# A change to a kernel

A Trainium2 kernel in Tile. Each change is traced through the code before it is run; then its result is given, and at the end why.

## The inputs

The reference program's inputs, by name, type and shape:

~~~text
x: float32 [4, 64, 256, 256]
L0_conv_c1_w: float32 [64, 64, 3, 3]
L0_conv_c1_b: float32 [64]
L0_conv_c2_w: float32 [128, 64]
L0_conv_c2_b: float32 [128]
L0_conv_sh_w: float32 [64, 1, 1, 3]
L0_conv_sh_b: float32 [64]
L0_conv_sv_w: float32 [64, 1, 3, 1]
L0_conv_sv_b: float32 [64]
L0_conv_gate_w: float32 [3, 64]
L0_conv_e0_w1: float32 [2, 64]
L0_conv_e0_b1: float32 [2]
L0_conv_e0_w2: float32 [2, 64]
L0_conv_e0_b2: float32 [2]
L0_conv_e0_w3: float32 [64, 2]
L0_conv_e0_b3: float32 [64]
L0_conv_e1_w1: float32 [4, 64]
L0_conv_e1_b1: float32 [4]
L0_conv_e1_w2: float32 [4, 64]
L0_conv_e1_b2: float32 [4]
L0_conv_e1_w3: float32 [64, 4]
L0_conv_e1_b3: float32 [64]
L0_conv_e2_w1: float32 [8, 64]
L0_conv_e2_b1: float32 [8]
L0_conv_e2_w2: float32 [8, 64]
L0_conv_e2_b2: float32 [8]
L0_conv_e2_w3: float32 [64, 8]
L0_conv_e2_b3: float32 [64]
L0_conv_proj_w: float32 [64, 64]
L0_conv_proj_b: float32 [64]
L1_conv_w1: float32 [64, 64, 3, 3]
L1_conv_b1: float32 [64]
L1_conv_gamma1: float32 [64]
L1_conv_beta1: float32 [64]
L1_conv_w2: float32 [64, 64, 3, 3]
L1_conv_b2: float32 [64]
L1_conv_gamma2: float32 [64]
L1_conv_beta2: float32 [64]
~~~

## The kernel

This version passes the check below.

~~~python
from collections import defaultdict
from contextlib import ExitStack
from itertools import zip_longest
import concourse.bass as bass
import concourse.tile as tile
from concourse import bass_isa, mybir
from concourse._compat import with_exitstack
F32 = mybir.dt.float32
F32R = mybir.dt.float32r
AF = mybir.ActivationFunctionType
ALU = mybir.AluOpType
AX = mybir.AxisListType
PSUM = bass.MemoryType.PSUM
DRAM = bass.MemoryType.DRAM
B, C, H, W = 4, 64, 256, 256
P = 128
NPAIR = H // 2
NSKEW = NPAIR + 1
PW = W + 2
GP = 2
GF = GP * W
NG = NPAIR // GP
NOCT = NG // 2
CG = 4
CPAIR = CG * GP
NCH = NG // CG
LOWS = (2, 4, 8)
NLOW = sum(LOWS)
GN_EPS = 1e-5
BN_EPS = 1e-5
KEEP = 14
QMAX = 127.0
ROUND = 12582912.0
@with_exitstack
def conv_preact_kernel(ctx: ExitStack, tc: tile.TileContext, io, col128, colset, col64):
    nc = tc.nc
    x_s = io["x"].rearrange("b c (two r) w -> b (c two) (r w)", two=2)
    out_v = io["out"].rearrange("b c (r two) w -> b two c r w", two=2)
    const = ctx.enter_context(tc.tile_pool(name="const", bufs=1))
    stat = ctx.enter_context(tc.tile_pool(name="stat", bufs=2))
    ring = ctx.enter_context(tc.tile_pool(name="ring", bufs=3))
    psum = ctx.enter_context(tc.tile_pool(name="psum", bufs=1, space=PSUM))
    dram = ctx.enter_context(tc.tile_pool(name="dram", bufs=1, space=DRAM))
    BANKS = {"c": 2, "a": 2, "p": 1, "k": 1, "o": 2}
    def bank(tag, name):
        return psum.tile([P, GP, W], F32, tag=tag, name=name, bufs=BANKS[tag])
    t1_d = [dram.tile([P, NPAIR, W], F32, name=f"t1_d{b}") for b in range(B)]
    y_d = [dram.tile([P, NPAIR, W], F32, name=f"y_d{b}") for b in range(B)]
    y_v = [t.rearrange("(slot c) (q half) w -> half slot c q w", slot=2, half=2) for t in y_d]
    h1_d = [dram.tile([P, NSKEW, W], F32, name=f"h1_d{b}") for b in range(B)]
    h2_d = [dram.tile([P, NPAIR, W], F32, name=f"h2_d{b}") for b in range(B)]
    def flat(t):
        return t.rearrange("p a b -> p (a b)")
    def chunk_in(name):
        return ring.tile([P, CPAIR + 2, PW], F32, tag="in", name=name)
    def dense_in(name, n):
        return flat(chunk_in(name))[:, 0 : n * W].rearrange("p (a b) -> p a b", b=W)
    layers = ExitStack()
    def split_tiles(pool, name):
        tiles = [
            [pool.tile([P, CPAIR + 1, PW], F32R, name=f"half_{name}{i}{j}", bufs=1) for j in range(2)]
            for i in range(2)
        ]
        for t in (*tiles[0], *tiles[1]):
            nc.gpsimd.memset(t.bitcast(F32)[:, :, 0 : PW : PW - 1], 0.0)
        return tiles
    halves = split_tiles(layers.enter_context(tc.tile_pool(name="halves1", bufs=1)), "1")
    work = layers.enter_context(tc.tile_pool(name="work", bufs=2))
    def chunk_out(name, tag, bufs):
        return work.tile([P, CPAIR, W], F32, tag=tag, name=name, bufs=bufs)
    low = work.tile([P, NG // 4, GF], F32, name="low", bufs=1)
    plan = defaultdict(list)
    def at(step, order, call, *args):
        plan[step, order].append((call, args))
    eps = const.tile([P, 1], F32, name="eps")
    nc.vector.memset(eps, GN_EPS)
    eps_bn = const.tile([P, 1], F32, name="eps_bn")
    nc.vector.memset(eps_bn, BN_EPS)
    ones = const.tile([P, P], F32, name="ones")
    nc.vector.memset(ones, 1.0)
    zeros = const.tile([P, PW], F32, name="zeros")
    nc.vector.memset(zeros, 0.0)
    m128 = const.tile([P, io["m128"].shape[1]], F32, name="m128")
    def c128(name):
        return m128[:, col128[name][0] : col128[name][1]]
    def conv_weights(w):
        return w.rearrange("p (k m o) -> p k m o", k=3, m=2)
    def column(name, n=1):
        return const.tile([P, n], F32, name=name)
    av = const.tile([P, 3, C], F32, name="av")
    sv_sum, sh_sum, sh_bias, tap_bias = (column(n) for n in ("sv_sum", "sh_sum", "sh_bias", "tap_bias"))
    end, ends = column("end", 2), column("ends", 2)
    outer = const.tile([P, W], F32, name="outer")
    wk = const.tile([P, 2, 2, 32], F32, name="wk")
    both = const.tile([P, P], F32, name="both")
    k_bias = column("k_bias")
    pw3 = const.tile([P, C], F32, name="pw3")
    pb3 = column("pb3", 3)
    wq = {n: const.tile([P, 6 * P], F32R, name=f"{n}_q") for n in ("w1", "w2")}
    w_scale = {n: column(f"scale_{n}") for n in ("w1", "w2")}
    sh = c128("sh")
    def weights():
        mset_t = chunk_out("mset", "o", 3)
        mset = flat(mset_t)[:, 0 : io["mset"].shape[1]]
        nc.sync.dma_start(mset, io["mset"])
        m64_t = chunk_out("m64", "o", 3)
        m64 = flat(m64_t)[0:C, 0 : io["m64"].shape[1]]
        nc.sync.dma_start(m64, io["m64"])
        def cset(name):
            return mset[:, colset[name][0] : colset[name][1]]
        def c64(name):
            return m64[:, col64[name][0] : col64[name][1]]
        nc.vector.tensor_tensor(flat(av), cset("c2_a"), cset("sv"), ALU.mult)
        nc.vector.tensor_reduce(sv_sum, c128("sv"), AX.X, ALU.add)
        nc.vector.tensor_reduce(sh_sum, sh, AX.X, ALU.add)
        nc.vector.tensor_scalar(sh_bias, sh_sum, c128("c2_ba"), c128("sh_b"), ALU.mult, ALU.add)
        nc.vector.tensor_scalar(tap_bias, sv_sum, sh_bias, c128("sv_b"), ALU.mult, ALU.add)
        for i in range(2):
            nc.vector.tensor_scalar(end[:, i : i + 1], sh[:, 2 * i : 2 * i + 1], c128("c2_ba"), None, ALU.mult)
        nc.vector.tensor_scalar(ends, end, sv_sum, None, ALU.mult)
        nc.vector.tensor_scalar(outer, zeros[:, 0:W], sh_bias, None, ALU.add)
        nc.vector.tensor_tensor(outer[:, 0 : W : W - 1], outer[:, 0 : W : W - 1], end, ALU.subtract)
        nc.vector.tensor_scalar(outer, outer, c128("sv_outer"), None, ALU.mult)
        nc.vector.memset(wk, 0.0)
        ps = bank("k", "ps_wk")
        nc.tensor.matmul(ps[:, 0, 0:NLOW], c64("c2_k"), c64("w2_t")[:, 0:NLOW], start=True, stop=True)
        for s in range(2):
            half = slice(s * C, s * C + C)
            for i in range(2):
                nc.vector.tensor_copy(wk[half, s, i, 16 * i : 16 * i + NLOW], ps[half, 0, 0:NLOW])
        nc.vector.memset(both, 0.0)
        ps = bank("p", "ps_kb")
        nc.tensor.matmul(ps[:, 0, 0:1], c64("w2_t"), c64("c2_bk"), start=True, stop=True)
        nc.vector.tensor_tensor(k_bias, ps[:, 0, 0:1], c128("e_b2"), ALU.add)
        ps = bank("o", "ps_pw3")
        nc.tensor.matmul(ps[:, 0, 0:C], c64("w3"), c64("proj_t")[:, 0:C], start=True, stop=True)
        nc.vector.tensor_copy(pw3, ps[:, 0, 0:C])
        ps = bank("o", "ps_pb3")
        nc.tensor.matmul(ps[:, 0, 0:3], c64("proj_t"), c64("b3"), start=True, stop=True)
        nc.vector.tensor_copy(pb3, ps[:, 0, 0:3])
        for name in ("w1", "w2"):
            w = cset(name)
            top = stat.tile([P, 1], F32, tag="s1", name=f"top_{name}")
            nc.vector.tensor_reduce(top, w, AX.X, ALU.max, apply_absolute_value=True)
            top_all = stat.tile([P, 1], F32, tag="s2", name=f"top_all_{name}")
            nc.gpsimd.partition_all_reduce(top_all, top, P, bass_isa.ReduceOp.max)
            scale = w_scale[name]
            nc.vector.tensor_scalar(scale, top_all, 1.0 / QMAX, None, ALU.mult)
            inv = stat.tile([P, 1], F32, tag="s3", name=f"inv_{name}")
            nc.vector.reciprocal(inv, scale)
            nc.vector.tensor_scalar(w, w, inv, ROUND, ALU.mult, ALU.add)
            nc.vector.tensor_scalar(w, w, ROUND, None, ALU.subtract)
            nc.vector.tensor_scalar(wq[name], w, QMAX, -QMAX, ALU.min, ALU.max)
    def combine(mv, n, avg, eps_t, out, name):
        mean = out[:, 0:1]
        ps = bank("k", f"ps_m_{name}")
        nc.tensor.matmul(ps[:, 0, 0:n], avg, mv[:, :, 0], start=True, stop=True)
        nc.vector.tensor_reduce(mean, ps[:, 0, 0:n], AX.X, ALU.add)
        nc.vector.tensor_scalar(mean, mean, 1.0 / n, None, ALU.mult)
        d = stat.tile([P, n], F32, tag="cd", name=f"d_{name}")
        nc.vector.tensor_scalar(d, mv[:, :, 0], mean, None, ALU.subtract)
        nc.vector.tensor_tensor(d, d, d, ALU.mult)
        nc.vector.tensor_tensor(d, d, mv[:, :, 1], ALU.add)
        ps = bank("p", f"ps_v_{name}")
        nc.tensor.matmul(ps[:, 0, 0:n], avg, d, start=True, stop=True)
        var = stat.tile([P, 1], F32, tag="cv", name=f"var_{name}")
        nc.vector.tensor_reduce(var, ps[:, 0, 0:n], AX.X, ALU.add)
        nc.scalar.activation(var, var, AF.Sqrt, bias=eps_t, scale=1.0 / n)
        nc.vector.reciprocal(out[:, 1:2], var)
    def group_norm(st, avg, out, name):
        mv = stat.tile([P, 1, 2], F32, tag="mv", name=f"mv_{name}")
        nc.vector.bn_aggr(mv[:, 0, :], flat(st))
        combine(mv, 1, avg, eps, out, name)
    def convolve(ps, w, tiles, i, n, matrices=(0, 1)):
        w = conv_weights(w)
        terms = [(kx, m, t) for m in matrices for kx in range(3) for t in tiles]
        for j, (kx, m, t) in enumerate(terms):
            nc.tensor.matmul(
                ps[:, 0:n, :],
                w[:, kx, m, :],
                t[:, i + m : i + m + n, kx : kx + W],
                start=(j == 0),
                stop=(j == len(terms) - 1),
            )
    def prepare(halves, y, k, a=0, e=CPAIR + 1):
        upper, lower = (t[:, a:e, 1 : 1 + W] for t in halves[k % 2])
        nc.scalar.activation(upper, y[:, a:e, :], AF.Copy)
        nc.vector.tensor_tensor(lower, y[:, a:e, :], upper.bitcast(F32), ALU.subtract)
    gn1, gn2, c1s, c1_bias = {}, {}, {}, {}
    bn1 = const.tile([P, B, 2], F32, name="bn1")
    bn2 = const.tile([P, B, 2], F32, name="bn2")
    st_x, x_in = {}, {}
    def stats_load(b, k, tag, bufs):
        x_in[b, k] = chunk_out(f"xs_in_{b}_{k}", tag, bufs)
        nc.sync.dma_start(flat(x_in[b, k]), x_s[b][:, k * CPAIR * W : (k + 1) * CPAIR * W])
    def stats_group(b, g):
        if g == 0:
            st_x[b] = stat.tile([P, NG, 6], F32, tag="st_x", name=f"st_x{b}")
        t = x_in[b, g // CG]
        i = g % CG * GP
        nc.vector.bn_stats(st_x[b][:, g, :], t[:, i : i + GP, :])
    def stats_end(b):
        own = stat.tile([P, 2], F32, tag="gx", name=f"gx_{b}")
        group_norm(st_x.pop(b), c128("avgx"), own, f"x{b}")
        gn1[b] = stat.tile([P, 2], F32, tag="gn1", name=f"gn1_{b}")
        ps = bank("k", f"ps_gx_{b}")
        nc.tensor.matmul(ps[:, 0, 0:2], c128("from_x"), own, start=True, stop=True)
        nc.vector.tensor_copy(gn1[b], ps[:, 0, 0:2])
        c1s[b] = stat.tile([P, 3, 3, C], F32, tag="c1s", name=f"c1s_{b}")
        nc.vector.tensor_scalar(
            c1s[b].rearrange("p a b c -> p (a b c)"), c128("c1"), gn1[b][:, 1:2], None, ALU.mult
        )
        for half in (slice(0, C), slice(C, P)):
            nc.vector.tensor_reduce(both[half, half], c1s[b][half].rearrange("p a b c -> p c (a b)"), AX.X, ALU.add)
        ps = bank("p", f"ps_cb_{b}")
        nc.tensor.matmul(ps[:, 0, 0:1], both, gn1[b][:, 0:1], start=True, stop=True)
        c1_bias[b] = stat.tile([P, 1], F32, tag="c1b", name=f"c1b_{b}")
        nc.vector.tensor_tensor(c1_bias[b], c128("c1_b"), ps[:, 0, 0:1], ALU.subtract)
    xs_of, hs, xss, k_sb, pooled, open_c, open_a = {}, {}, {}, {}, {}, {}, {}
    queued = mybir.DependencyInfo(mybir.DependencyClass.NoSync, mybir.DependencyReason.DATA)
    finished = mybir.DependencyInfo(mybir.DependencyClass.Sync, mybir.DependencyReason.DATA)
    tick = column("tick")
    phase, between, done = [], [], []
    def depend(ins, others, how):
        for i in others:
            tc.add_manual_dep(ins.ins, i.ins.name, how, reason="bank change")
    def divide(ins):
        if phase:
            last = phase.pop()
            depend(last, phase, queued)
            phase.clear()
            depend(ins, [last], queued)
            done[:] = [nc.gpsimd.memset(tick, 0.0)]
            depend(done[0], [last], finished)
        between[:] = [ins]
    def quarter(ps, out_half, in_half, w, rhs, at_out, **flags):
        o, i = (slice(h * C, h * C + C) for h in (out_half, in_half))
        ins = nc.tensor.matmul(ps[o, at_out[0] : at_out[1], :], w[i], rhs[i], **flags)
        if phase:
            depend(ins, phase[:1], queued)
        else:
            depend(ins, between, queued)
            depend(ins, done, finished)
        phase.append(ins)
    def rounds(*lists):
        for calls in zip_longest(*lists):
            for call in calls:
                if call:
                    quarter(*call[0], **call[1])
    def front_load(b, k):
        x = xs_of[b, k] = chunk_in(f"x_{b}_{k}")
        for half, slot, first in ((0, 1, 0), (0, 2, 1), (1, 0, -1), (1, 1, 2)):
            row, last = 2 * k * CPAIR + first, min(2 * (k + 1) * CPAIR, H - 1)
            if row < 0:
                row, slot = row + 4, slot + 2
            n = (last - row) // 4 + 1
            if slot == 0 or (half, slot) == (0, 1) or n > CG:
                n = min(n, CG + 1)
            else:
                n = min(n, CG)
            nc.sync.dma_start(
                x[half * C : half * C + C, slot : slot + 2 * n - 1 : 2, 1 : 1 + W],
                io["x"][b][:, row : row + 4 * n - 3 : 4, :],
            )
    def front_pad(b, k):
        x, mean = xs_of[b, k], gn1[b][:, 0:1]
        edges = zeros[:, 0 : 2 * CPAIR + 4].rearrange("p (a b) -> p a b", b=2)
        nc.gpsimd.tensor_scalar(x[:, :, 0 : PW : PW - 1], edges, mean, None, ALU.add)
        if k == 0:
            nc.gpsimd.tensor_scalar(x[C:P, 0, :], zeros[C:P], mean[C:P], None, ALU.add)
        if k == NCH - 1:
            nc.gpsimd.tensor_scalar(x[0:C, CPAIR + 1, :], zeros[0:C], mean[0:C], None, ALU.add)
    def conv_tile(b, n, t, in_half, first, last):
        ps, x = open_c[n, t], xs_of[b, n // 2]
        base = 4 * (n % 2) + 1
        if in_half == t:
            terms = ([(1, base), (2, base + 1)], [(0, base), (1, base + 1)])
        elif t == 0:
            terms = ([(0, base - 1)], [(2, base)])
        else:
            terms = ([(0, base + 1)], [(2, base + 2)])
        lists = []
        for out_half in range(2):
            calls = [(ky, kx, slot) for ky, slot in terms[out_half] for kx in range(3)]
            lists.append(
                [
                    (
                        (ps, out_half, in_half, c1s[b][:, ky, kx, :], x[:, slot : slot + 3 : 2, kx : kx + W], (0, GP)),
                        dict(start=(first and i == 0), stop=(last and i == len(calls) - 1)),
                    )
                    for i, (ky, kx, slot) in enumerate(calls)
                ]
            )
        return lists
    def front_conv_a(b, n):
        if n == 0:
            pooled[b] = stat.tile([P, NG], F32, tag="pooled", name=f"pooled_{b}")
        for t in range(2):
            open_c[n, t] = bank("c", f"ps_c_{b}_{n}_{t}")
        rounds(*conv_tile(b, n, 0, 0, True, False), *conv_tile(b, n, 1, 1, True, False))
    def front_conv_b(b, n):
        rounds(*conv_tile(b, n, 1, 0, False, True), *conv_tile(b, n, 0, 1, False, True))
        for t in range(2):
            h = hs[b, n, t] = work.tile([P, GP, W], F32, tag=f"h{t}", name=f"h_{b}_{n}_{t}", bufs=5)
            nc.scalar.activation(flat(h), flat(open_c.pop((n, t))), AF.Gelu, bias=c1_bias[b])
    def taps_lists(b, n, slot, in_half, first, last):
        ps = open_a[n, slot]
        own = [(hs[b, n, t], (0, GP), 0) for t in range(2)]
        above = [(hs[b, n - 1, 1], (0, 1), 1)] if n > 0 else []
        above += [(hs[b, n, 1], (1, 2), 0)]
        below = [(hs[b, n, 0], (0, 1), 1)]
        below += [(hs[b, n + 1, 0], (1, 2), 0)] if n < NOCT - 1 else []
        terms = {
            (0, 0): ([(1, [own[0]])], [(1, [own[1]])]),
            (0, 1): ([(2, [own[0]]), (0, above)], [(0, [own[0]]), (2, [own[1]])]),
            (1, 0): ([(0, [own[0]]), (2, [own[1]])], [(0, [own[1]]), (2, below)]),
            (1, 1): ([(1, [own[0]])], [(1, [own[1]])]),
        }[slot, in_half]
        lists = []
        for out_half in range(2):
            calls = [(tap, *piece) for tap, pieces in terms[out_half] for piece in pieces]
            lists.append(
                [
                    (
                        (ps, out_half, in_half, av[:, tap, :], h[:, q : q + to[1] - to[0], :], to),
                        dict(start=(first and i == 0), stop=(last and i == len(calls) - 1)),
                    )
                    for i, (tap, h, to, q) in enumerate(calls)
                ]
            )
        return lists
    def front_taps_a(b, n):
        for slot in range(2):
            open_a[n, slot] = bank("a", f"ps_a_{b}_{n}_{slot}")
        rounds(*taps_lists(b, n, 1, 0, True, False), *taps_lists(b, n, 0, 1, True, False))
    def front_taps_b(b, n):
        rounds(*taps_lists(b, n, 0, 0, False, True), *taps_lists(b, n, 1, 1, False, True))
        for slot in range(2):
            ps = open_a.pop((n, slot))
            t = work.tile([P, GP, W], F32, tag="t", name=f"t_{b}_{n}_{slot}")
            nc.scalar.activation(flat(t), flat(ps), AF.Identity, bias=tap_bias, scale=sh[:, 1:2])
            nc.vector.scalar_tensor_tensor(
                t[:, :, 1:W], ps[:, :, 0 : W - 1], sh[:, 0:1], t[:, :, 1:W], ALU.mult, ALU.add
            )
            nc.vector.scalar_tensor_tensor(
                t[:, :, 0 : W - 1], ps[:, :, 1:W], sh[:, 2:3], t[:, :, 0 : W - 1], ALU.mult, ALU.add
            )
            nc.vector.tensor_tensor(
                t[:, :, 0 : W : W - 1],
                t[:, :, 0 : W : W - 1],
                ends.unsqueeze(1).to_broadcast([P, GP, 2]),
                ALU.subtract,
            )
            if n == 0 and slot == 0:
                nc.vector.tensor_tensor(t[0:C, 0, :], t[0:C, 0, :], outer[0:C], ALU.subtract)
            if n == NOCT - 1 and slot == 1:
                nc.vector.tensor_tensor(t[C:P, 1, :], t[C:P, 1, :], outer[C:P], ALU.subtract)
            g = 2 * n + slot
            xss[b, g] = work.tile([P, GF], F32, tag="xs", name=f"xs_{b}_{g}", bufs=6)
            nc.scalar.activation(xss[b, g], flat(t), AF.Gelu, accum_out=pooled[b][:, g : g + 1])
    def front_k(b, j):
        ps = bank("k", f"ps_k_{b}_{j}")
        for t in range(2):
            for q in range(4):
                nc.tensor.matmul(
                    flat(ps)[32 * q : 32 * q + 32],
                    wk[:, q % 2, t, :],
                    flat(hs[b, 2 * j + q // 2, t]),
                    start=(t == 0),
                    stop=(t == 1),
                )
        k_sb[b, j] = work.tile([P, GF], F32, tag="k", name=f"k_{b}_{j}")
        nc.scalar.activation(k_sb[b, j], flat(ps), AF.Identity, bias=k_bias)
    def front_proj(b, n, slot):
        g = 2 * n + slot
        ps = bank("p", f"ps_p_{b}_{g}")
        divide(nc.tensor.matmul(flat(ps), c128("proj"), xss[b, g], start=True, stop=True))
        k, i = n // 2, 4 * (n % 2) + 1 + slot
        t1 = xs_of[b, k][:, i : i + 3 : 2, 1 : 1 + W]
        nc.vector.tensor_tensor(t1, ps, t1, ALU.add)
        if g % CG == CG - 1:
            nc.sync.dma_start(t1_d[b][:, k * CPAIR : (k + 1) * CPAIR, :], xs_of[b, k][:, 1 : CPAIR + 1, 1 : 1 + W])
    def front_divide(b, n):
        ps = bank("p", f"ps_n_{b}_{n}")
        divide(nc.tensor.matmul(ps[:, 0, 0:1], ones, ones[:, 0:1], start=True, stop=True))
    def front_q(b, j):
        ps = bank("k", f"ps_q_{b}_{j}")
        for q in range(4):
            nc.tensor.matmul(
                flat(ps)[32 * q : 32 * q + 32], c128("e_w1"), xss.pop((b, 4 * j + q)), start=True, stop=True
            )
        nc.vector.scalar_tensor_tensor(low[:, j, :], flat(ps), c128("e_b1"), k_sb.pop((b, j)), ALU.add, ALU.mult)
    wm, out_bias, ys, st_y = {}, {}, {}, {}
    def gate(b):
        psum_t = stat.tile([P, 1], F32, tag="s1", name=f"psum_{b}")
        nc.vector.tensor_reduce(psum_t, pooled.pop(b), AX.X, ALU.add)
        spread = stat.tile([P, P], F32, tag="spread", name=f"spread_{b}", bufs=1)
        nc.vector.tensor_scalar(spread, ones, psum_t, 1.0 / (H * W), ALU.mult, ALU.mult)
        ps = bank("o", f"ps_g_{b}")
        nc.tensor.matmul(ps[:, 0, 0:3], spread, c128("gate"), start=True, stop=True)
        lg = stat.tile([P, 3], F32, tag="lg", name=f"lg_{b}")
        nc.vector.tensor_copy(lg, ps[:, 0, 0:3])
        mx = stat.tile([P, 1], F32, tag="s2", name=f"mx_{b}")
        nc.vector.tensor_reduce(mx, lg, AX.X, ALU.max)
        nc.vector.tensor_scalar(lg, lg, mx, None, ALU.subtract)
        g = stat.tile([P, 3], F32, tag="gate", name=f"gate_{b}")
        nc.scalar.activation(g, lg, AF.Exp)
        tot = stat.tile([P, 1], F32, tag="s3", name=f"tot_{b}")
        nc.vector.tensor_reduce(tot, g, AX.X, ALU.add)
        nc.vector.reciprocal(tot, tot)
        nc.vector.tensor_scalar(g, g, tot, None, ALU.mult)
        keep = stat.tile([P, 3], F32, tag="keep", name=f"keep_{b}")
        beat = stat.tile([P, 2], F32, tag="beat", name=f"beat_{b}")
        for e in range(3):
            for n, o in enumerate(j for j in range(3) if j != e):
                nc.vector.tensor_tensor(
                    beat[:, n : n + 1], g[:, o : o + 1], g[:, e : e + 1], ALU.is_ge if o < e else ALU.is_gt
                )
            nc.vector.tensor_tensor(keep[:, e : e + 1], beat[:, 0:1], beat[:, 1:2], ALU.mult)
        nc.vector.tensor_scalar(keep, keep, -1.0, 1.0, ALU.mult, ALU.add)
        nc.vector.tensor_tensor(g, g, keep, ALU.mult)
        wm[b] = stat.tile([P, 2, C], F32, tag="wm", name=f"wm_{b}")
        for par in range(2):
            pick = stat.tile([P, 3], F32, tag="pick", name=f"pick_{b}_{par}")
            nc.vector.tensor_tensor(pick, g, c128(f"of_{par}"), ALU.mult)
            row = stat.tile([P, 1], F32, tag="row", name=f"row_{b}_{par}")
            nc.vector.tensor_reduce(row, pick, AX.X, ALU.add)
            nc.vector.tensor_scalar(wm[b][:, par, :], pw3, row, None, ALU.mult)
        pick = stat.tile([P, 3], F32, tag="pick", name=f"pick_{b}_b")
        nc.vector.tensor_tensor(pick, g, pb3, ALU.mult)
        out_bias[b] = stat.tile([P, 1], F32, tag="ob", name=f"ob_{b}")
        nc.vector.tensor_reduce(out_bias[b], pick, AX.X, ALU.add)
        nc.vector.tensor_tensor(out_bias[b], out_bias[b], c128("proj_b"), ALU.add)
    def out_load(b, k):
        ys[b, k] = chunk_out(f"y_{b}_{k}", "o", 3)
        nc.sync.dma_start(ys[b, k], t1_d[b][:, k * CPAIR : (k + 1) * CPAIR, :])
    def out_groups(b, j):
        if j == 0:
            st_y[b] = stat.tile([P, NG, 6], F32, tag="st_y", name=f"st_y{b}", bufs=1)
        pss = []
        for g in (2 * j, 2 * j + 1):
            q = slice(32 * (g % 4), 32 * (g % 4) + 32)
            ps = bank("o", f"ps_o_{b}_{g}")
            nc.tensor.matmul(flat(ps), flat(wm[b])[q], low[q, g // 4, :], start=True, stop=True)
            pss.append(ps)
        for g, ps in zip((2 * j, 2 * j + 1), pss):
            k, i = g // CG, g % CG // 2 * 4 + g % 2
            y = ys[b, k][:, i : i + 3 : 2, :]
            nc.vector.scalar_tensor_tensor(y, ps, out_bias[b], y, ALU.add, ALU.add)
            nc.vector.bn_stats(st_y[b][:, g, :], y)
            if g % CG == CG - 1:
                y = ys.pop((b, k))
                for half in range(2):
                    for slot in range(2):
                        nc.sync.dma_start(
                            y_v[b][half, slot][:, k * CG : (k + 1) * CG],
                            y[half * C : half * C + C, slot : CPAIR - 1 + slot : 2],
                        )
    def out_end(b):
        gn2[b] = const.tile([P, 3], F32, name=f"gn2_{b}")
        group_norm(st_y.pop(b), c128("avg4"), gn2[b][:, 0:2], f"y{b}")
        nc.vector.tensor_scalar(gn2[b][:, 2:3], gn2[b][:, 0:1], gn2[b][:, 1:2], -1.0, ALU.mult, ALU.mult)
    y_in, h_out, st_h = {}, {}, {}
    def conv1_load(b, k):
        y = y_in[b, k] = dense_in(f"yn_{b}_{k}", CPAIR + 1)
        a = 1 if k == 0 else 0
        nc.sync.dma_start(y[:, a : CPAIR + 1, :], y_d[b][:, k * CPAIR + a - 1 : (k + 1) * CPAIR, :])
    def conv1_prepare(b, k):
        y = y_in.pop((b, k))
        a = 1 if k == 0 else 0
        if k == 0:
            nc.gpsimd.memset(y[:, 0, :], 0.0)
        nc.scalar.activation(y[:, a:, :], y[:, a:, :], AF.Identity, bias=gn2[b][:, 2:3], scale=gn2[b][:, 1:2])
        prepare(halves, y, k)
    def conv1(b, s):
        if s == 0:
            st_h[b] = stat.tile([P, NG + 1, 6], F32, tag="st_h", name=f"st_h{b}")
        k, i = s // CG, s % CG * GP
        st = st_h[b]
        ps = bank("ca"[s % 2], f"ps_h_{b}_{s}")
        if s < NG:
            if i == 0:
                h_out[b] = chunk_out(f"h1_{b}_{k}", "s", 2)
            h = h_out[b][:, i : i + GP, :]
            convolve(ps, wq["w1"], halves[k % 2], i, GP)
            nc.scalar.activation(h, ps, AF.Identity, bias=c128("b1"), scale=w_scale["w1"])
            if s == 0:
                nc.vector.bn_stats(st[0:C, NG, :], h[0:C, 0, :])
                nc.vector.bn_stats(st[:, 0, :], h[:, 1, :])
            else:
                nc.vector.bn_stats(st[:, s, :], h)
            if s % CG == CG - 1:
                nc.scalar.dma_start(h1_d[b][:, k * CPAIR : (k + 1) * CPAIR, :], h_out.pop(b))
        else:
            h = stat.tile([P, 1, W], F32, tag="h_end", name=f"h_end_{b}")
            convolve(ps, wq["w1"], halves[(NCH - 1) % 2], CPAIR, 1, (0,))
            nc.scalar.activation(h, ps[:, 0:1, :], AF.Identity, bias=c128("b1"), scale=w_scale["w1"])
            nc.vector.bn_stats(st[C:P, NG, :], h[C:P, 0, :])
            nc.scalar.dma_start(h1_d[b][:, NPAIR:NSKEW, :], h)
            nc.vector.bn_aggr(bn1[:, b, :], flat(st_h.pop(b)))
    for k in range(NCH):
        stats_load(0, k, *(("s", 2), ("o", 3))[k % 2])
        if k == 0:
            nc.sync.dma_start(m128, io["m128"])
        for g in range(k * CG, (k + 1) * CG):
            stats_group(0, g)
    for k in range(2):
        front_load(0, k)
    weights()
    stats_end(0)
    for k in range(2):
        front_pad(0, k)
    F_STEPS = NOCT
    CONV1 = B * F_STEPS
    def plan_front(b):
        t = b * F_STEPS
        for k in range(NCH):
            if b > 0 or k >= 2:
                at(t + 2 * k - 1, 0, front_load, b, k)
                at(t + 2 * k - 1, 1, front_pad, b, k)
        for n in range(NOCT):
            at(t + n, 2, front_conv_a, b, n)
            at(t + n, 5, front_conv_b, b, n)
            at(t + n + 2, 6, front_taps_a, b, n)
            at(t + n + 2, 9, front_taps_b, b, n)
            at(t + n + 3, 3, front_proj, b, n, 0)
            at(t + n + 3, 7, front_proj, b, n, 1)
        for j in range(NG // 4):
            at(t + 2 * j + 3, 4, front_k, b, j)
            at(t + 2 * j + 4, 8, front_q, b, j)
        if b == 0:
            for n in range(3):
                at(n, 3, front_divide, b, n)
                at(n, 7, front_divide, b, n)
        at(t + NOCT + 2, 1, gate, b)
    def plan_stats(b, t, per):
        for k in range(NCH):
            at(t + int((k - 1) * CG / per), 0, stats_load, b, k, "s", 2)
        for g in range(NG):
            at(t + int(g / per), 10, stats_group, b, g)
        at(t + int(NG / per) + 1, 10, stats_end, b)
    def plan_out(b, t, per, order):
        for k in range(NCH):
            at(t + int((k - 1.5) * 2 / per) - 1, 0, out_load, b, k)
        for j in range(NG // 2):
            at(t + int(j / per), order, out_groups, b, j)
        at(t + int(NG / 2 / per) + 1, 10, out_end, b)
    def plan_conv1(b):
        t = CONV1 + b * (NG + 1)
        for k in range(NCH):
            at(CONV1 - 1 + 2 * k if b == 0 and k < 3 else t + 4 * k - 9, 0, conv1_load, b, k)
            at(t + (-1, 2)[k] if b == 0 and k < 2 else t + 4 * k - 4, 1, conv1_prepare, b, k)
        for s in range(NG + 1):
            at(t + s, 2, conv1, b, s)
    for b in range(B):
        plan_front(b)
        if b < B - 1:
            plan_stats(b + 1, b * F_STEPS + 2, 2.35)
        plan_out(b, (b + 1) * F_STEPS + 3, 1.25 if b < B - 1 else 0.25, 4)
        plan_conv1(b)
    for key in sorted(plan):
        for call, args in plan[key]:
            call(*args)
    def bn_affine(mv, gamma, beta, out, name):
        ms = stat.tile([P, 2], F32, tag="ms", name=f"ms_{name}")
        combine(mv, B, c128("avg2"), eps_bn, ms, name)
        nc.vector.tensor_tensor(out[:, 0:1], ms[:, 1:2], c128(gamma), ALU.mult)
        t = stat.tile([P, 1], F32, tag="s1", name=f"t_{name}")
        nc.vector.tensor_tensor(t, ms[:, 0:1], out[:, 0:1], ALU.mult)
        nc.vector.tensor_tensor(out[:, 1:2], c128(beta), t, ALU.subtract)
    h_in = {}
    chunks = [(b, k) for b in range(B) for k in range(NCH)]
    def conv2_load(i):
        b, k = chunks[i]
        h = h_in[i] = dense_in(f"h_{b}_{k}", CPAIR + 1)
        nc.sync.dma_start(h, h1_d[b][:, k * CPAIR : (k + 1) * CPAIR + 1, :])
    def conv2_prepare(i):
        b, k = chunks[i]
        h = h_in.pop(i)
        cuts = (0, GP + 1, CPAIR + 1) if i == 0 else (0, CPAIR + 1)
        for a, e in zip(cuts, cuts[1:]):
            nc.scalar.activation(h[:, a:e, :], h[:, a:e, :], AF.Relu, bias=ss1[:, 1:2], scale=ss1[:, 0:1])
            if k == 0 and a == 0:
                nc.gpsimd.memset(h[C:P, 0, :], 0.0)
            if k == NCH - 1:
                nc.gpsimd.memset(h[0:C, CPAIR, :], 0.0)
            prepare(halves2, h, k, a, e)
    for i in range(2):
        conv2_load(i)
    ss1 = const.tile([P, 2], F32, name="ss1")
    bn_affine(bn1, "g1", "be1", ss1, "bn1")
    layers.close()
    kept = ctx.enter_context(tc.tile_pool(name="kept", bufs=1, reuse_waits="tile"))
    halves_pool = ExitStack()
    halves2 = split_tiles(
        halves_pool.enter_context(tc.tile_pool(name="halves2", bufs=1, reuse_waits="tile")), "2"
    )
    conv2_prepare(0)
    h2 = {}
    def chunk_h2(b, k):
        h2[b, k] = kept.tile([P, CPAIR, W], F32, tag="h2", name=f"h2_{b}_{k}", bufs=KEEP)
        return h2[b, k]
    for i, (b, k) in enumerate(chunks):
        if k == 0:
            st = stat.tile([P, NG, 6], F32, tag="st_h", name=f"st_h2_{b}")
        h = chunk_h2(b, k)
        for n in range(CG):
            if n == 0 and i + 2 < len(chunks):
                conv2_load(i + 2)
            if n == 0 and i + 1 < len(chunks):
                conv2_prepare(i + 1)
            ps = bank("ca"[n % 2], f"ps_h2_{b}_{k}_{n}")
            convolve(ps, wq["w2"], halves2[k % 2], n * GP, GP)
            o = h[:, n * GP : (n + 1) * GP, :]
            nc.scalar.activation(o, ps, AF.Identity, bias=c128("b2"), scale=w_scale["w2"])
            nc.vector.bn_stats(st[:, k * CG + n, :], o)
        if i < len(chunks) - KEEP:
            nc.scalar.dma_start(h2_d[b][:, k * CPAIR : (k + 1) * CPAIR, :], h)
            del h2[b, k]
        if k == NCH - 1:
            nc.vector.bn_aggr(bn2[:, b, :], flat(st))
    steps = chunks[-KEEP:] + chunks[:-KEEP]
    shift = const.tile([P, B], F32, name="shift")
    ss2 = const.tile([P, 2], F32, name="ss2")
    y_of = {}
    halves_pool.close()
    end = ctx.enter_context(tc.tile_pool(name="end", bufs=2, reuse_waits="tile"))
    AHEAD = 4
    def end_load(i):
        b, k = steps[i]
        if i % 5 < 3:
            y_of[i] = dense_in(f"y_end_{b}_{k}", CPAIR)
        else:
            y_of[i] = end.tile([P, CPAIR, W], F32, tag="y", name=f"y_end_{b}_{k}")
        nc.sync.dma_start(y_of[i], y_d[b][:, k * CPAIR : (k + 1) * CPAIR, :])
    for i in range(AHEAD):
        end_load(i)
    bn_affine(bn2, "g2", "be2", ss2, "bn2")
    for b in range(B):
        nc.vector.tensor_scalar(shift[:, b : b + 1], gn2[b][:, 2:3], ss2[:, 1:2], None, ALU.add)
    for i, (b, k) in enumerate(steps):
        if i + AHEAD < len(steps):
            end_load(i + AHEAD)
        y, h = y_of.pop(i), h2.pop((b, k))
        v = end.tile([P, CPAIR, W], F32, tag="v", name=f"v_{b}_{k}")
        nc.scalar.activation(v, y, AF.Identity, bias=shift[:, b : b + 1], scale=gn2[b][:, 1:2])
        nc.vector.scalar_tensor_tensor(h, h, ss2[:, 0:1], v, ALU.mult, ALU.add)
        nc.vector.scalar_tensor_tensor(h, h, 0.0, y, ALU.max, ALU.add)
        for par in range(2):
            nc.sync.dma_start(out_v[b, par][:, k * CPAIR : (k + 1) * CPAIR, :], h[par * C : (par + 1) * C])
        j = i - 3 + KEEP
        if i >= 3 and j < len(steps):
            b2, k2 = steps[j]
            nc.sync.dma_start(chunk_h2(b2, k2), h2_d[b2][:, k2 * CPAIR : (k2 + 1) * CPAIR, :])
def _packed(parts, rows):
    import numpy as np
    at, cols, n = {}, [], 0
    for name, a in parts.items():
        a = np.asarray(a).reshape(rows, -1)
        at[name] = (n, n + a.shape[1])
        cols.append(a)
        n += a.shape[1]
    return np.ascontiguousarray(np.concatenate(cols, axis=1)), at
def _layout(a):
    import numpy as np
    f = np.float32
    def pair(t, taps):
        z = np.zeros_like(t[..., 0, :])
        return np.concatenate(
            [np.stack([z if k is None else t[..., k, :] for k in outs], -2) for outs in taps]
        )
    N = None
    TO_SKEWED = (((N, 0), (0, 1)), ((1, 2), (2, N)))
    TO_ALIGNED = (((1, 0), (0, N)), ((N, 2), (2, 1)))
    def conv(w, how):
        t = w.transpose(1, 3, 2, 0)
        return np.stack([pair(t, taps) for taps in how], 2)
    def twice(v):
        return np.concatenate([v, v])
    def diagonal(m):
        z = np.zeros_like(m)
        return np.concatenate([np.concatenate([m, z], 1), np.concatenate([z, m], 1)])
    def rank_rows(v):
        v = np.concatenate([v, np.zeros((16 - NLOW, v.shape[1]), f)])
        return np.tile(v, (8, 1))
    e = [{k: np.asarray(a[f"L0_conv_e{i}_{k}"]) for k in ("w1", "b1", "w2", "b2", "w3", "b3")} for i in range(3)]
    l0 = {k[8:]: np.asarray(v) for k, v in a.items() if k.startswith("L0_conv_")}
    l1 = {k[8:]: np.asarray(v) for k, v in a.items() if k.startswith("L1_conv_")}
    w1, w2 = (np.concatenate([x[k] for x in e]) for k in ("w1", "w2"))
    w3 = np.concatenate([x["w3"] for x in e], axis=1)
    low_b1, low_b2 = (np.concatenate([x[k] for x in e])[:, None] for k in ("b1", "b2"))
    sv = l0["sv_w"].reshape(C, 3)
    c2_a = l0["c2_w"][:C].T
    expert = np.repeat(np.arange(3), LOWS)
    of = np.zeros((2, 4, 2, 16, 3), f)
    for par in range(2):
        of[par, :, par, np.arange(NLOW), expert] = 1.0
    chan = np.arange(P) % C
    m128 = {
        "c1": twice(l0["c1_w"].transpose(1, 2, 3, 0)),
        "e_w1": diagonal(np.concatenate([w1.T, np.zeros((C, 16 - NLOW), f)], 1)),
        "proj": diagonal(l0["proj_w"].T),
        "avg4": (chan[:, None] // 2 == chan[None] // 2).astype(f) / 4,
        "avg2": (chan[:, None] == chan[None]).astype(f) / 2,
        "avgx": (np.arange(P)[:, None] // 4 == np.arange(P)[None] // 4).astype(f) / 4,
        "from_x": (np.arange(P)[:, None] == 2 * chan[None]).astype(f),
        "gate": twice(l0["gate_w"].T),
        "of_0": of[0], "of_1": of[1],
        "sh": twice(l0["sh_w"].reshape(C, 3)),
        "sv": twice(sv), "sv_outer": np.concatenate([sv[:, 0], sv[:, 2]]),
        "e_b1": rank_rows(low_b1), "e_b2": rank_rows(low_b2),
        "c1_b": twice(l0["c1_b"]), "c2_ba": twice(l0["c2_b"][:C]), "sh_b": twice(l0["sh_b"]),
        "sv_b": twice(l0["sv_b"]), "proj_b": twice(l0["proj_b"]),
        "b1": twice(l1["b1"]), "g1": twice(l1["gamma1"]), "be1": twice(l1["beta1"]),
        "b2": twice(l1["b2"]), "g2": twice(l1["gamma2"]), "be2": twice(l1["beta2"]),
    }
    mset = {
        "w1": conv(l1["w1"], TO_SKEWED), "w2": conv(l1["w2"], TO_ALIGNED),
        "c2_a": twice(np.stack([c2_a] * 3, 1)), "sv": twice(np.stack([sv.T] * C)),
    }
    m64 = {
        "c2_k": np.tile(l0["c2_w"][C:], (1, 2)),
        "c2_bk": l0["c2_b"][C:],
        "w2_t": rank_rows(w2).T,
        "w3": rank_rows(w3.T).T,
        "proj_t": np.tile(l0["proj_w"].T, (1, 2)),
        "b3": np.stack([x["b3"] for x in e], 1),
    }
    return _packed(m128, P), _packed(mset, P), _packed(m64, C)
def kernel(**inputs):
    import numpy as _np
    import concourse.bacc as _bacc
    from concourse.bass_utils import run_bass_kernel_spmd as _run
    (m128, col128), (mset, colset), (m64, col64) = _layout(inputs)
    arrays = {"x": _np.ascontiguousarray(inputs["x"]), "m128": m128, "mset": mset, "m64": m64}
    nc = _bacc.Bacc("TRN2", target_bir_lowering=False, num_devices=1, dynamic_dma_scratch_size=1024)
    io = {n: nc.dram_tensor(f"in_{n}", a.shape, F32, kind="ExternalInput").ap() for n, a in arrays.items()}
    io["out"] = nc.dram_tensor("out_0", (B, C, H, W), F32, kind="ExternalOutput").ap()
    with tile.TileContext(nc) as tc:
        conv_preact_kernel(tc, io, col128, colset, col64)
    r = _run(nc, [{f"in_{n}": a for n, a in arrays.items()}], core_ids=[0])
    return r.results[0]["out_0"]
~~~

## The check

Each version is built for the chip and then run in the instruction-level simulator with its race detector on. The run must end, and the outputs must be finite and agree with the reference within bounds. A version can fail by a data race, a semaphore race, a deadlock, NaN or inf, wrong values, a read of memory that it has not written, or a refusal by the build. The simulator fills memory that was never written with NaN and refuses most reads of bytes that still belong to an earlier tile. Tile gives a tile its slot at its first write; tiles of one tag take their slots in the order in which the code first writes them, while other ready work may be reordered; a deadlock over slots is found when the kernel is built.

## Change 1, to the kernel above

~~~diff
--- before.py
+++ after.py
@@ -182,10 +182,12 @@
                 start=(j == 0),
                 stop=(j == len(terms) - 1),
             )
-    def prepare(halves, y, k, a=0, e=CPAIR + 1):
+    def prepare(halves, y, k, a=0, e=CPAIR + 1, do=("upper", "lower")):
         upper, lower = (t[:, a:e, 1 : 1 + W] for t in halves[k % 2])
-        nc.scalar.activation(upper, y[:, a:e, :], AF.Copy)
-        nc.vector.tensor_tensor(lower, y[:, a:e, :], upper.bitcast(F32), ALU.subtract)
+        if "upper" in do:
+            nc.scalar.activation(upper, y[:, a:e, :], AF.Copy)
+        if "lower" in do:
+            nc.vector.tensor_tensor(lower, y[:, a:e, :], upper.bitcast(F32), ALU.subtract)
     gn1, gn2, c1s, c1_bias = {}, {}, {}, {}
     bn1 = const.tile([P, B, 2], F32, name="bn1")
     bn2 = const.tile([P, B, 2], F32, name="bn2")
@@ -466,12 +468,14 @@
         a = 1 if k == 0 else 0
         nc.sync.dma_start(y[:, a : CPAIR + 1, :], y_d[b][:, k * CPAIR + a - 1 : (k + 1) * CPAIR, :])
     def conv1_prepare(b, k):
-        y = y_in.pop((b, k))
+        y = y_in[b, k]
         a = 1 if k == 0 else 0
         if k == 0:
             nc.gpsimd.memset(y[:, 0, :], 0.0)
         nc.scalar.activation(y[:, a:, :], y[:, a:, :], AF.Identity, bias=gn2[b][:, 2:3], scale=gn2[b][:, 1:2])
-        prepare(halves, y, k)
+        prepare(halves, y, k, do=("upper",))
+    def conv1_lower(b, k):
+        prepare(halves, y_in.pop((b, k)), k, do=("lower",))
     def conv1(b, s):
         if s == 0:
             st_h[b] = stat.tile([P, NG + 1, 6], F32, tag="st_h", name=f"st_h{b}")
@@ -517,7 +521,7 @@
         for k in range(NCH):
             if b > 0 or k >= 2:
                 at(t + 2 * k - 1, 0, front_load, b, k)
-                at(t + 2 * k - 1, 1, front_pad, b, k)
+                at(t + 2 * k - 1, 6, front_pad, b, k)
         for n in range(NOCT):
             at(t + n, 2, front_conv_a, b, n)
             at(t + n, 5, front_conv_b, b, n)
@@ -535,13 +539,13 @@
         at(t + NOCT + 2, 1, gate, b)
     def plan_stats(b, t, per):
         for k in range(NCH):
-            at(t + int((k - 1) * CG / per), 0, stats_load, b, k, "s", 2)
+            at(t + int((k - 1) * CG / per), 11, stats_load, b, k, "s", 2)
         for g in range(NG):
             at(t + int(g / per), 10, stats_group, b, g)
         at(t + int(NG / per) + 1, 10, stats_end, b)
     def plan_out(b, t, per, order):
         for k in range(NCH):
-            at(t + int((k - 1.5) * 2 / per) - 1, 0, out_load, b, k)
+            at(max(t + int((k - 1.5) * 2 / per) - 1, t - 2), 5, out_load, b, k)
         for j in range(NG // 2):
             at(t + int(j / per), order, out_groups, b, j)
         at(t + int(NG / 2 / per) + 1, 10, out_end, b)
@@ -550,6 +554,7 @@
         for k in range(NCH):
             at(CONV1 - 1 + 2 * k if b == 0 and k < 3 else t + 4 * k - 9, 0, conv1_load, b, k)
             at(t + (-1, 2)[k] if b == 0 and k < 2 else t + 4 * k - 4, 1, conv1_prepare, b, k)
+            at(t + (-1, 2)[k] if b == 0 and k < 2 else t + 4 * k - 4, 10, conv1_lower, b, k)
         for s in range(NG + 1):
             at(t + s, 2, conv1, b, s)
     for b in range(B):
@@ -558,9 +563,12 @@
             plan_stats(b + 1, b * F_STEPS + 2, 2.35)
         plan_out(b, (b + 1) * F_STEPS + 3, 1.25 if b < B - 1 else 0.25, 4)
         plan_conv1(b)
-    for key in sorted(plan):
-        for call, args in plan[key]:
-            call(*args)
+    with tc.manual_schedule(
+        engines={mybir.EngineType.SP, mybir.EngineType.DVE, mybir.EngineType.Pool}
+    ):
+        for key in sorted(plan):
+            for call, args in plan[key]:
+                call(*args)
     def bn_affine(mv, gamma, beta, out, name):
         ms = stat.tile([P, 2], F32, tag="ms", name=f"ms_{name}")
         combine(mv, B, c128("avg2"), eps_bn, ms, name)
~~~

### Trace

1. Hunks, in order.
 - `prepare` gains `do`; the ACT `upper` copy and the DVE `lower` subtraction (both into `halves[k % 2]`) can be issued separately.
 - `conv1_prepare` keeps `y_in[b, k]` and writes only `upper`; new `conv1_lower` pops it and writes `lower`. Ring tag "in", 3 slots.
 - `front_pad` moves from order 1 to 6 (Pool, tile `xs_of`).
 - `stats_load` moves from order 0 to 11 (work tag "s", 2 slots).
 - `out_load` moves from order 0 to 5, its step clamped to at least t-2 (work tag "o", 3 slots).
 - `conv1_lower` is planned at the prepare's step, order 10.
 - The plan runs under `tc.manual_schedule` for SP, DVE and Pool.

2. Constants: NPAIR=128, NG=64, NOCT=32, CG=4, CPAIR=8, NCH=16, CONV1=128. If the three queues keep code order, the danger is a tile whose first write is coded before the last use of the tile holding its slot. The SP queue would then stand on work behind it. The test for each tag: does every reuse come later in the plan than the release?

3. Does `stats_load` at order 11 still precede its reader at order 10? Load k is at t+int((k-1)*4/2.35), group 4k at t+int(4k/2.35). k=0: -1 against 0. k=1: 0 against 1. k=8: 11 against 13. k=15: 23 against 25. The unrounded gap is 1.70, so at least one whole step; `x_in[b, k]` exists at each read. Slots: load k takes the slot of k-2, last read by group 4k-5 at int((4k-5)/2.35), which is not above int((4k-4)/2.35). In a shared step, 10 sorts before 11. k=2: group 3 at 1, load at 1, order 11. Release always comes first, which the old order 0 did not give. The last load, for b=3, is at 66+23=89, long before `h_out` takes tag "s" at 128.

4. `out_load`, per=1.25, t=(b+1)*32+3. Offsets: k=0: int(-2.4)-1=-3, clamped to -2; k=1 and k=2: -1; k=3: +1; k=4: +3; k=15: +20. Chunk k is first read at int(1.6k): 0, 1, 3, 4, 6, and 24 for k=15, always a later step. Chunk k-3's stores are issued at j=2k-5: for k=3, j=1 at 0, load at 1; for k=4, j=3 at 2, load at 3; for k=15, j=25 at 20 order 4, load at 20 order 5. Order 5 is what makes the last case safe.

5. The b=3 case: per=0.25, t=131. Offsets k=0: -13 and k=1: -5, both clamped to -2, step 129; k=2: +3; k=3: +11; k=15: +107. Chunk 0 is stored at j=1, +4, before load 3; chunk 12 is stored at +100, before +107. Readers at +8k are later than every load. Across batches: b=2 has t=99 and its last groups at 99+24=123, before 129; b=0 ends at 59 and b=1 first loads at 65. The source `t1_d[b]` chunk k is stored at 32b+2k+4, earlier than each load: chunk 0 of b=3 at 100, chunk 15 at 130 against a load at 238. The clamp prevents a load at 118 that would need slots still owed to b=2.

6. `front_pad` at order 6: pad k is at t+2k-1, and its first reader is `front_conv_a` for n=2k at t+2k, order 2. Is another conv reading chunk k earlier? `xs_of[b, n // 2]` shows none. `gn1[b]` for b=1 is set by `stats_end` at 2+27+1=30, the pad at 31. The tile's first write is `front_load`, order 0 of the same step. Edge columns, and the whole edge rows for k=0 and k=15, are therefore written before the matmuls, and no DMA row overlaps them.

7. Ring tag "in" in the front: load k at t+2k-1 needs chunk k-3, whose t1 store is coded at t+2(k-3)+4 = t+2k-2, order 7. It is earlier. Across batches, chunk 0 of b+1 at 32b+31 needs chunk 13, stored at 32b+30.

8. Tag "in" in conv1: the tile now lives until `conv1_lower`. b=0 loads: 127, 129, 131, then k=3 also at 131. They need front chunks 13 (126), 14 (128), 15 (130), and conv1 chunk 0, whose lower is at 127 order 10. k=4 loads at 135 against lower(1) at 130; k=5 at 139 against lower(2) at 132. In general t+4k-9 follows t+4k-16. For the next batch, load 0 is at previous t+56 and chunk 13's lower at +48. The longer life fits.

9. Are both halves complete before `convolve`? b=0: lower(0) at 127, s=0 at 128; lower(1) at 130, s=4 at 132; lower(2) at 132 order 10, s=8 at 136. Does lower(2) damage `halves[0]` while still wanted? Its last reader s=3 is at 131. Does the next `upper` replace the one lower subtracts? upper(4) comes eight steps on. For b>0, k=0 at t-4 = previous t+61, and `halves[0]` was last read at +59; the end call at +64 uses `halves[1]`, rewritten from +65. The subtraction reads the same normalised `y`, with row 0 zeroed by Pool for k=0, and tracked dependencies join ACT to DVE.

10. Other tags under in-order DVE. h0/h1, 5 slots: n is last read at t+n+3, reused at t+n+5. "xs", 6 slots: 4j..4j+3 end at t+2j+4, reuse at t+2j+5. "k", 2 slots: j ends one step later. `st_y`, one slot: out_end at t+26, next at t+32. `low[:, j]`: batch b is read by 3+int(1.6j+0.8), rewritten at 2j+4 order 8; for j=0, 3 against 4; for j=15, 27 against 34. PSUM tags "p", "k" and "o" are consumed within each call, "c" and "a" within the step.

11. Can Pool's `tick` memset, on which later `quarter` calls depend, form a ring with pads? The memset waits for an earlier matmul; a pad waits for its tile's slot, which waits for an earlier t1 store, DVE add and projection. `depend` edges also point only backwards. With every edge and slot release backwards, the earliest unissued instruction can always go.

12. Manual queue order does not supply data safety, and need not. The Trainium skill's DMA page says completion is not FIFO per issuing engine; the DRAM and SBUF tiles are still pool tiles whose accesses Tile tracks. PE accumulation order keeps its explicit edges: `quarter` and `divide` are untouched. The internals of `manual_schedule` are not printed.

13. Forecast: no fault was found. The riskiest access is `conv1_lower` reading ring data after its step's conv1; it closes because it is planned at t+4k-4 order 10, before reuse by the load of k+3 and before conv1 at t+4k. The slot cycles that fixed queues could cause are removed by orders 5 and 11 and the clamp. The remaining doubt is the unprinted scheduler call. A pass is expected.

Verdict before the run: it passes the check (chance of passing: 86 in 100).

### Result

The version passed the check. It also gave the right result on a Trainium2 chip.

## Why change 1 passed

A near version deadlocked:

~~~text
DeadlockException: Deadlock detected!
Tile y_0_5_4065 (needed by I-4066, InstDMACopy from kernel.py::438) is waiting for a slot of tag 'o' of pool 'work' (bufs=3); all of that tag's slots are held by y_0_2_3490, y_0_3_3753, y_0_4_3966.
Tile ps_o_0_16_4329 (needed by I-4330, InstMatmult from kernel.py::446) is waiting for a slot of tag 'o' of pool 'psum' (bufs=2); all of that tag's slots are held by ps_o_0_14_4221, ps_o_0_15_4223.
Tile ps_k_1_3_4337 (needed by I-4338, InstMatmult from kernel.py::367) is waiting for a slot of tag 'k' of pool 'psum' (bufs=1); all of that tag's slots are held by ps_q_1_2_4266.
[cut]
~~~

From that version to this one:

~~~diff
--- before.py
+++ after.py
@@ -540,5 +540,5 @@
     def plan_stats(b, t, per):
         for k in range(NCH):
-            at(t + int((k - 1) * CG / per), 0, stats_load, b, k, "s", 2)
+            at(t + int((k - 1) * CG / per), 11, stats_load, b, k, "s", 2)
         for g in range(NG):
             at(t + int(g / per), 10, stats_group, b, g)
@@ -546,5 +546,5 @@
     def plan_out(b, t, per, order):
         for k in range(NCH):
-            at(t + int((k - 1.5) * 2 / per) - 1, 0, out_load, b, k)
+            at(max(t + int((k - 1.5) * 2 / per) - 1, t - 2), 5, out_load, b, k)
         for j in range(NG // 2):
             at(t + int(j / per), order, out_groups, b, j)
~~~

The tightest place is `out_load` on tag "o" of pool "work", three slots, with SP, DVE and Pool under `tc.manual_schedule`.

In the near version, `out_load(0, 5)` falls at 35 + int(3.5 * 1.6) - 1 = 39, order 0. Chunk 2, whose slot it needs, is stored by `out_groups` at j=5: 35 + int(5/1.25) = 39, order 4. The load's `nc.sync.dma_start` is thus coded ahead of the stores, also `nc.sync.dma_start`, that free its slot. The message names this: `y_0_5_4065` waits while `y_0_2_3490`, `y_0_3_3753` and `y_0_4_3966` hold all three. Earlier loads escape: k=4 is at 38, chunk 1's stores at 37.

The rest is likely fallout: `front_load(1, 4)` at 39 is planned behind the stuck load, so the quarters that read its tile wait, and then DVE, which must free `ps_o_0_14_4221` and `ps_q_1_2_4266`.

Order 5 puts the load behind the stores in step 39, and in the other ties. The clamp moves batch 3's first load from 118 to 129, past batch 2's last groups at 123; without it, chunk 12's stores at 119 would come too late (not run).

The rule, that a load on an ordered queue must follow the release of its slot where that release waits for work behind the load, comes from code and message; the scheduler's internals are not printed.

The trace in hindsight. The forecast was right. Step 4 decided it: the stores of chunk k-3 against the load of chunk k, with the tie at k=15 (20 order 4, 20 order 5) closed by order 5. The same tie at k=5 is the one the near version died on. Step 5 found the clamp's purpose. Steps 11 and 12 leaned on the unprinted behaviour of `tc.manual_schedule`; the result settles that doubt for this plan, and the near message fits queues kept in code order.

To carry over. When a change fixes the order of a DMA queue, check for each multi-slot tag that every load is coded after the stores that free its slot, including ties within one step and the change between batches.
